# A change to a kernel

A Trainium2 kernel in raw Bass. Each change is traced through the code before it is run; then its result is given, and at the end why.

## The inputs

From the reference program:

~~~python
kernel_name = 'mk_adaln_d1_jaxref_r8_2d99ca'
_drawn_inputs = setup_inputs
def setup_inputs(seed: int=0):
    np.random.seed(seed)
    _w = jnp.asarray
    def _L0_attn_setup():
        import jax, jax.numpy as jnp
        import numpy as np
        B, S, D = (2, 256, 128)
        H = 16
        DK = 128
        DV = 128
        EPS = 1e-05
        key = jax.random.key(seed)
        k1, k2, k3, k4 = jax.random.split(key, 4)
        x = jax.random.normal(k1, (B, S, D), dtype=jnp.float32)
        Wq = jax.random.normal(k2, (DK, D), dtype=jnp.float32) * 0.02
        Wk = jax.random.normal(k3, (DK, D), dtype=jnp.float32) * 0.02
        Wv = jax.random.normal(k4, (DV, D), dtype=jnp.float32) * 0.02
        return {'x': x, 'Wq': Wq, 'Wk': Wk, 'Wv': Wv}
    _L0_attn_in = _L0_attn_setup()
    def _L0_ffn_setup():
        import jax, jax.numpy as jnp
        import numpy as np
        B, S, D, H, E, K = (2, 256, 128, 256, 8, 2)
        key = jax.random.key(seed)
        ks = jax.random.split(key, 8)
        s_in = 1.0 / np.sqrt(D)
        s_hid = 1.0 / np.sqrt(H)
        return {'x': jax.random.normal(ks[0], (B, S, D), dtype=jnp.float32), 'w1': jax.random.normal(ks[1], (E, D, H), dtype=jnp.float32) * s_in, 'b1': jax.random.normal(ks[2], (E, H), dtype=jnp.float32) * 0.01, 'w2': jax.random.normal(ks[3], (E, D, H), dtype=jnp.float32) * s_in, 'b2': jax.random.normal(ks[4], (E, H), dtype=jnp.float32) * 0.01, 'w3': jax.random.normal(ks[5], (E, H, D), dtype=jnp.float32) * s_hid, 'b3': jax.random.normal(ks[6], (E, D), dtype=jnp.float32) * 0.01, 'gate_w': jax.random.normal(ks[7], (D, E), dtype=jnp.float32) * s_in}
    _L0_ffn_in = _L0_ffn_setup()
    _L0_c = _w((lambda *s: np.random.randn(*s).astype(np.float32) * 0.05)(16, 128))
    _L0_wmod = _w((lambda *s: np.random.randn(*s).astype(np.float32) * 0.05)(128, 6 * 128) * 128 ** (-0.5))
    _d = {'L0_attn_x': _L0_attn_in['x'], 'L0_attn_Wq': _L0_attn_in['Wq'], 'L0_attn_Wk': _L0_attn_in['Wk'], 'L0_attn_Wv': _L0_attn_in['Wv'], 'L0_ffn_w1': _L0_ffn_in['w1'], 'L0_ffn_b1': _L0_ffn_in['b1'], 'L0_ffn_w2': _L0_ffn_in['w2'], 'L0_ffn_b2': _L0_ffn_in['b2'], 'L0_ffn_w3': _L0_ffn_in['w3'], 'L0_ffn_b3': _L0_ffn_in['b3'], 'L0_ffn_gate_w': _L0_ffn_in['gate_w'], 'L0_c': _L0_c, 'L0_wmod': _L0_wmod}
    _x0 = _d['L0_attn_x']
    _d['L0_attn_x'] = jax.random.normal(jax.random.fold_in(jax.random.key(seed), 1), (16, 512, 128), dtype=_x0.dtype)
    del _x0
    return _d
def setup_inputs(seed=0):
    import zlib
    import numpy as np
    out = dict(_drawn_inputs(seed))
    spreads = {}
    factors = {'L0_attn_Wq': 8.0,
     'L0_attn_Wk': 8.0,
     'L0_attn_Wv': 8.0,
     'L0_ffn_b1': 50.381,
     'L0_ffn_b2': 53.035,
     'L0_ffn_b3': 30.673}
    for name, (base, spread) in spreads.items():
        noise = np.random.default_rng([zlib.crc32(name.encode()), seed]).standard_normal(out[name].shape)
        drawn = base * np.exp(spread * noise) if base else spread * noise
        out[name] = jnp.asarray(drawn.astype(out[name].dtype))
    for name, factor in factors.items():
        out[name] = (out[name] * factor).astype(out[name].dtype)
    return out
~~~

## The kernel

This version passes the check below. Parts that the changes do not touch are left out, as marked.

~~~python
from contextlib import ExitStack
import numpy as np
import concourse.bass as bass
from concourse import mybir
F32 = mybir.dt.float32
BF16 = mybir.dt.bfloat16
F32R = mybir.dt.float32r
U32 = mybir.dt.uint32
I32 = mybir.dt.int32
ALU = mybir.AluOpType
ACT = mybir.ActivationFunctionType
AX_X = mybir.AxisListType.X
P = 128
NB, S, D = 16, 512, 128
# ... lines 15 to 17 left out
PARTS = 3
Q_SLOTS = ((0, 3, 0), (3, 2, 1), (5, 1, 2))
K_SLOTS = (0, 3), (3, 2), (5, 1)
ROWS = 6 * DK
HALF = 64
# ... lines 23 to 29 left out
MCOLS = 32
BUFS = 3
TT = S // P
E, HID = 8, 256
HC = HID // P
EPS = 1e-5
GROUPS = ((0, 12), (12, 16))
BLK = 512
BT = BLK // P
BLOCKS = [((last - first) * S * 2 + E * (BLK - 1)) // BLK for first, last in GROUPS]
CAPS = [(last - first) * S + BLK for first, last in GROUPS]
BASES = [sum(E * cap for cap in CAPS[:g]) for g in range(len(GROUPS))]
SPARE = sum(E * cap for cap in CAPS)
WIDE = D + 2
AT_W, AT_TOKEN = D, D + 1
IDLE_TOKEN = 2 * NB * S
IDLE = 16
IDLE_STEP = 2 * 2 * TT
# ... lines 48 to 53 left out
WCOPY = 4
TWO_ONES = 0x3F803F80
DMA = 16
# ... lines 57 to 70 left out
    order = [(what, f, 0) for f in range(2) for what in FRONT]
    for b in range(NB + 1):
        order += [u[1:] for u in misc_uses(b)]
    order += [
        ("z_turn", 14, 0), ("mean", 15, 0), ("h_turn", 14, 0), ("var", 15, 0), ("logits", 14, 0), ("pos", 14, 0),
        ("z_turn", 15, 0), ("h_turn", 15, 0), ("logits", 15, 0), ("pos", 15, 0), ("count", 1, 0),
    ]
    return {u: n for n, u in enumerate(order)}
MISC = misc_table()
def misc_index(what, b, g=0):
# ... lines 81 to 86 stand in the diff
    ctx = ExitStack()
    with ctx:
        def sb(name, shape, dt=F32):
            return ctx.enter_context(nc.sbuf_tensor(name, shape, dt))
        def sem(name):
            return ctx.enter_context(nc.semaphore(name))
        def dram(name, shape, dt=F32):
            return nc.dram_tensor(name, shape, dt, kind="Internal").ap()
        q_dram = dram("q_dram", [2, PARTS, DK, HEADS, G, TOK], BF16)
        k_dram = dram("k_dram", [2, PARTS, DK, HEADS, G, TOK], BF16)
        v_dram = dram("v_dram", [S, D])
        h_dram = dram("h_dram", [NB, D, S])
        o_dram = dram("o_dram", [2, P, 4, S])
        inv_dram = dram("inv_dram", [2, G, S])
        x2_dram = dram("x2_dram", [NB, S, D])
        mod_dram = dram("mod_dram", [NB, 3 * D])
        rows_dram = dram("rows_dram", [SPARE + IDLE * BLK, WIDE])
        y2_dram = dram("y2_dram", [IDLE_TOKEN + IDLE * BLK, D])
# ... lines 105 to 111 stand in the diff
        region = sb("region", [P, len(GROUPS), E])
        first_e = sb("first_e", [1, E, E])
        block_no = sb("block_no", [1, max(BLOCKS)])
        jump_base = sb("jump_base", [1, len(GROUPS), E])
        wq_sb = sb("wq_sb", [P, D])
        wk_sb = sb("wk_sb", [P, D])
        wv_sb = sb("wv_sb", [P, D])
        w3b_all = sb("w3b_all", [P, E, W3B])
        gw_sb = sb("gw_sb", [P, E])
        wmod_sb = sb("wmod_sb", [P, 6, D])
        c_sb = sb("c_sb", [P, NB])
        c_silu = sb("c_silu", [P, NB])
        mod = sb("mod", [P, 6, NB])
        mod_abs = sb("mod_abs", [P, 2, NB])
        mod_sign = sb("mod_sign", [P, 2, NB])
        mod_rows = sb("mod_rows", [NB, 3, D])
        bias_sb = sb("bias_sb", [P, 2 * HC + 1, E])
        v_land = sb("v_land", [P, HEADS * 4, DK])
# ... lines 130 to 140 stand in the diff
        k_f = sb("k_f", [P, S])
        v_f = sb("v_f", [P, TT, D])
        q_rest = sb("q_rest", [P, S])
        k_rest = sb("k_rest", [P, S])
        q_parts = sb("q_parts", [P, PARTS, S], BF16)
        k_parts = sb("k_parts", [P, PARTS, S], BF16)
        neg_max = sb("neg_max", [P, 2, 2, MCOLS // 2])
        max_rest = sb("max_rest", [P, 2, MCOLS // 2])
        max_parts = sb("max_parts", [P, 2, PARTS, MCOLS // 2], BF16)
        max_rows = sb("max_rows", [PARTS * MCOLS, P], BF16)
# ... lines 151 to 174 left out
        f_ve = sb("f_ve", [P, TT])
        f_rstd = sb("f_rstd", [P, TT])
# ... lines 177 to 179 left out
        rows = sb("rows", [P, 2, 2, TT, WIDE])
# ... lines 181 to 204 left out
        idle_at = [sb(f"idle_at{g}", [1, E], I32) for g in range(len(GROUPS))]
        passed = sb("passed", [1, max(BLOCKS), E])
        jumped = sb("jumped", [1, max(BLOCKS), E])
        block_e_f = sb("block_e_f", [1, max(BLOCKS)])
        block_at_f = sb("block_at_f", [1, max(BLOCKS)])
        block_e = [sb(f"block_e{g}", [1, max(BLOCKS)], I32) for g in range(len(GROUPS))]
        block_at = [sb(f"block_at{g}", [1, max(BLOCKS)], I32) for g in range(len(GROUPS))]
        w12_parts = sb("w12_parts", [P, E, 2, 2 * HID], F32R)
        Qt, Kt = [], []
        with ExitStack() as attention:
# ... lines 215 to 220 stand in the diff
        row_in = [sb(f"row_in{i}", [P, BT, WIDE]) for i in range(RING)]
        yt = sb("yt", [P, BLK])
        w12_cur = [sb(f"w12_cur{i}", [P, 2, 2 * HID], F32R) for i in range(2)]
        w3b_cur = [sb(f"w3b_cur{i}", [P, W3B]) for i in range(3)]
        ht_first = [sb(f"ht_first{i}", [P, BLK], F32R) for i in range(2)]
        ht_rest = [sb(f"ht_rest{i}", [P, BLK], F32R) for i in range(2)]
        y_rows = [sb(f"y_rows{i}", [P, BT, D]) for i in range(Y_RING)]
        gb_in = sb("gb_in", [P, 2, D])
        hidden = [probs[:, HC * i:HC * i + HC] for i in range(2)]
        gate_act = [probs[:, 4 + i] for i in range(2)]
# ... lines 231 to 249 left out
        s_clear_odd = sem("s_clear_odd")
        s_c_silu = sem("s_c_silu")
        s_mod_mm = sem("s_mod_mm")
        s_mod_chain = sem("s_mod_chain")
        s_mod = sem("s_mod")
        s_mod_turn = sem("s_mod_turn")
        s_mod_rows = sem("s_mod_rows")
        s_mod_stored = sem("s_mod_stored")
        s_bias_in = sem("s_bias_in")
        s_w3b = sem("s_w3b")
# ... lines 260 to 265 stand in the diff
        s_x_rstd = sem("s_x_rstd")
        s_x_shift = sem("s_x_shift")
        s_x_norm = sem("s_x_norm")
        s_h_stored = sem("s_h_stored")
        s_split_q = [sem(f"s_split_q{i}") for i in range(4)]
        s_split_k = [sem(f"s_split_k{i}") for i in range(4)]
        s_q_stored = sem("s_q_stored")
        s_k_stored = sem("s_k_stored")
        s_v_stored = sem("s_v_stored")
# ... lines 275 to 310 left out
        s_f_rstd = sem("s_f_rstd")
# ... lines 312 to 332 left out
        s_idle_row = sem("s_idle_row")
# ... lines 334 to 360 left out
        def has(b, first, last):
            return not isinstance(b, int) or first <= b <= last
# ... lines 363 to 374 left out
        def split(eng, src, rest, parts, done, k):
            eng.tensor_copy(parts[:, 0], src).then_inc(done[0], 1)
            eng.wait_ge(done[0], k + 1)
            eng.tensor_tensor(rest, src, parts[:, 0], ALU.subtract).then_inc(done[1], 1)
# ... lines 379 to 382 left out
        def set_ones(eng, buf, done):
            for first in (32, HALF + 32):
                eng.memset(Kt[buf][first:first + 32].rearrange("p n q -> p (n q)").bitcast(I32), TWO_ONES)\
                    .then_inc(done, 1)
        @block.sync
        def _(sp):
            sp.dma_start(x_in[:], x[0].rearrange("(t p) c -> p t c", p=P)).then_inc(s_x_in, DMA)
            for dst, src in (
                (wmod_sb[:].rearrange("p j c -> p (j c)"), wmod), (c_sb[:], cT),
# ... lines 392 to 397 stand in the diff
            def front_store(b, what):
                if what == "x_turn":
                    wait_apart(sp, s_misc_read, misc_index("x_turn", b) + 1)
                    sp.dma_start(h_dram[b], hT[:]).then_inc(s_h_stored, DMA)
                if what == "q":
                    sp.wait_ge(s_split_q[3], b + 1)
                    if b >= 2:
                        sp.wait_ge(s_q_landed[b % 2], b // 2 * LOADS * DMA)
                    for i in range(PARTS):
# ... lines 407 to 411 left out
                        sp.wait_ge(s_k_landed[b % 2], b // 2 * LOADS * DMA)
                    for i in range(PARTS):
                        sp.dma_start(k_dram[b % 2, i].rearrange("d n g s -> g d n s"),
                                     k_parts[:, i].rearrange("c (n s) -> c n s", s=TOK)).then_inc(s_k_stored, DMA)
                if what == "v":
                    sp.wait_ge(s_misc_read, misc_index("v", b) + 1)
                    sp.wait_ge(s_v_loaded, b * 4 * DMA)
                    sp.dma_start(v_dram.rearrange("(t p) c -> p t c", p=P), v_f[:]).then_inc(s_v_stored, DMA)
            def q_load(b):
# ... lines 421 to 426 stand in the diff
                        row = HALF * a + DK * slot
                        sp.dma_start(Qt[buf][row:row + DK * count].rearrange("r n q -> r (n q)"),
                                     q_dram[b % 2, part:part + 1, :, N8 * a:N8 * a + N8]
                                     .rearrange("i d n g s -> i d (n g s)")
                                     .broadcast_to([count, DK, N8 * S])).then_inc(s_q_landed[b % 2], DMA)
            def k_load(b):
                buf = b % BUFS
                if b >= BUFS:
                    sp.wait_ge(s_b, (b - BUFS + 1) * STEPS)
                elif b == 0:
# ... lines 437 to 440 left out
                for a in range(2):
                    for slot, count in K_SLOTS:
                        row = HALF * a + DK * slot
                        sp.dma_start(Kt[buf][row:row + DK * count].rearrange("r n q -> r (n q)"),
# ... lines 445 to 487 left out
            def mod_load(f):
                if f >= 2:
                    sp.wait_ge(s_h_row, 2 * (f - 1))
                elif f == 0:
# ... lines 492 to 494 left out
            def idle_fill(k):
                sp.wait_ge(s_idle_row, k + 2)
                first = SPARE + IDLE_STEP * P * k
                sp.dma_start(rows_dram[first:first + IDLE_STEP * P].rearrange("(p j) c -> p (j c)", p=P),
                             rows[:].rearrange("p f k t c -> p (f k t c)")).then_inc(s_idle_filled, DMA)
            def idle_store(g):
                sp.wait_ge(s_table, TABLE * (g + 1))
                for e in range(E):
                    at = sp.value_load(idle_at[g][0:1, e:e + 1], min_val=0, max_val=SPARE)
                    idle = SPARE + e * BLK
                    sp.dma_start(rows_dram[bass.ds(at, BLK)], rows_dram[idle:idle + BLK]).then_inc(s_idle, DMA)
# ... lines 506 to 510 left out
            def row_load(n):
# ... lines 512 to 514 left out
                at = sp.value_load(block_at[g][0:1, i:i + 1], min_val=0, max_val=SPARE + (IDLE - 1) * BLK)
                if n >= RING:
                    scattered(sp, n - RING)
                sp.dma_start(row_in[n % RING][:].rearrange("p t c -> p (t c)"),
                             rows_dram[bass.ds(at, BLK)].rearrange("(p t) c -> p (t c)", t=BT))\
# ... lines 520 to 576 left out
            def expert_load():
                for k, src in enumerate((w1, w2)):
                    sp.dma_start(w12_parts[:, :, 1, HID * k:HID * (k + 1)].bitcast(F32), src.rearrange("e i h -> i e h"))\
# ... lines 580 to 583 left out
                for k, src in enumerate((b1T, b2T)):
                    sp.dma_start(bias_sb[:, HC * k:HC * k + HC], src.rearrange("(c p) e -> p c e", p=P))\
# ... lines 586 to 628 left out
        def _(pool):
# ... lines 630 to 632 left out
            pool.memset(neg_half[:], -0.5).then_inc(s_const, 1)
# ... lines 634 to 663 left out
            def split_q(b):
                wait_apart(pool, s_misc_read, misc_index("q", b) + 1)
                if later(b):
                    wait_apart(pool, s_q_stored, b * PARTS * DMA)
                split(pool, q_f[:], q_rest[:], q_parts, s_split_q, b)
            def split_k(b):
                wait_apart(pool, s_misc_read, misc_index("k", b) + 1)
                if later(b):
                    wait_apart(pool, s_k_stored, b * PARTS * DMA)
                split(pool, k_f[:], k_rest[:], k_parts, s_split_k, b)
            def split_max(b, side):
                n = 2 * b + side
                pool.wait_ge(s_max, (n + 1) * STEPS // 2)
                if n:
                    pool.wait_ge(s_misc_full, misc_index("max_rows", (n - 1) // 2, (n - 1) % 2) + 1)
                split(pool, neg_max[:, side], max_rest[:], max_parts[:].rearrange("p a i n -> p i a n"), s_split_max, n)
            def relay_v(b, par):
                wait_apart(pool, s_v_loaded, (b + 1) * 4 * DMA)
# ... lines 682 to 690 stand in the diff
            def y_normal(b):
                pool.wait_ge(s_y_rstd, b + 1)
                if b:
                    pool.wait_ge(s_z, b)
                pool.tensor_tensor(y_scale[:], mod[:, 2, b:b + 1], y_rstd[:], ALU.mult).then_inc(s_y_scale, 1)
                pool.wait_ge(s_y_scale, b + 1)
                if b:
                    pool.wait_ge(s_misc_full, misc_index("z_turn", b - 1) + 1)
                pool.tensor_scalar(z[:], y[:], y_mean[:], y_scale[:], ALU.subtract, ALU.mult).then_inc(s_z, 1)
            def add_h(b):
                pool.wait_ge(s_back, (b + 1) * 6 * DMA)
                for a in range(2):
                    half = slice(S // 2 * a, S // 2 * (a + 1))
                    pool.tensor_tensor(attn[:, half].rearrange("p (j i s) -> p j i s", j=4, i=2),
                                       num[:, 2 * a:2 * a + 2].rearrange("p i (j s) -> p j i s", s=TOK),
                                       den_inv[:, half].rearrange("p (j i s) -> p j i s", j=4, i=2), ALU.mult)\
                        .then_inc(s_attn, 1)
                pool.wait_ge(s_attn, 2 * (b + 1))
                if later(b):
                    pool.wait_ge(s_z, b)
# ... lines 711 to 717 stand in the diff
                pool.wait_ge(s_mod_all[par], (f // 2 + 1) * DMA)
                pool.tensor_tensor(f_scaled[:], f_norm[:], mod_all[:, par, 1].unsqueeze(1).broadcast_to([P, TT, D]),
                                   ALU.mult).then_inc(s_f_scaled, 1)
                pool.wait_ge(s_f_scaled, f + 1)
                if f >= 2:
                    pool.wait_ge(s_scattered[par], 2 * TT * (f // 2) * DMA)
                else:
                    pool.wait_ge(s_idle_filled, IDLE * BLK // (IDLE_STEP * P) * DMA)
                for k in range(2):
                    pool.tensor_tensor(rows[:, par, k, :, 0:D], f_scaled[:],
                                       mod_all[:, par, 0].unsqueeze(1).broadcast_to([P, TT, D]), ALU.add)\
                        .then_inc(s_h_row, 1)
                tokens(f)
            def tokens(f):
                if f >= NB - 2:
                    pool.wait_ge(s_scattered[f % 2], 2 * TT * (f // 2) * DMA)
                for k in range(2):
                    pool.iota(rows[:, f % 2, k, :, AT_TOKEN].bitcast(I32), [[2 * P, TT]], base=2 * S * f + k,
                              channel_multiplier=2).then_inc(s_token, 1)
            def idle_rows(k):
                pool.wait_ge(s_idle_row, 1)
                if k:
                    pool.wait_ge(s_idle_filled, k * DMA)
                pool.iota(rows[:].rearrange("p f k t c -> p (f k t) c")[:, :, AT_TOKEN].bitcast(I32), [[1, IDLE_STEP]],
                          base=IDLE_TOKEN + IDLE_STEP * P * k, channel_multiplier=IDLE_STEP).then_inc(s_idle_row, 1)
            def front_hits(f):
                par = f % 2
                starts = f in (first for first, last in GROUPS)
# ... lines 746 to 748 left out
                pool.tensor_tensor(hits[:], pick[:, 0], pick[:, 1], ALU.add).then_inc(s_hits, 1)
# ... lines 750 to 754 left out
                for t in range(1, TT + 1):
                    pool.wait_ge(s_ahead, (TT + 1) * f + t)
                    to = ahead[:, par, t] if t < TT else in_all[:, group_of(f)]
                    pool.tensor_tensor(to, ahead[:, par, t - 1], hits[:, t - 1], ALU.add).then_inc(s_ahead, 1)
                pool.wait_ge(s_ahead, (TT + 1) * (f + 1))
            def front_slots(f):
# ... lines 761 to 766 left out
                pool.tensor_copy(rows[:, par, :, :, AT_W], score[:]).then_inc(s_w_col, 1)
# ... lines 768 to 771 left out
            def scatter(f, k):
                for t in range(TT):
                    pool.indirect_dma_start(rows_dram, bass.IndirectOffsetOnAxis(ap=slot[:, k, t:t + 1], axis=0),
                                            rows[:, f % 2, k, t], None).then_inc(s_scattered[f % 2], DMA)
            def stage(b, par):
# ... lines 777 to 788 left out
                if has(b, 1, NB - 3):
                    split_q(b + 2)
                if has(b, 2, NB + 1):
                    add_h(b - 2)
                if has(b, 1, NB - 3):
                    split_k(b + 2)
                if b in (1, 2):
                    idle_rows(2 * b - 1)
                if has(b, 0, NB - 1):
                    split_max(b, 0)
                if b == 2:
                    expert_bias()
# ... lines 801 to 808 stand in the diff
                    y_power(b - 2)
                if b == NB:
                    y_normal(b - 2)
# ... lines 812 to 827 stand in the diff
                for t in range(BT):
                    pool.indirect_dma_start(y2_dram,
                                            bass.IndirectOffsetOnAxis(
                                                ap=row_in[n % RING][:, t, AT_TOKEN:AT_TOKEN + 1].bitcast(U32), axis=0),
                                            y_rows[n % Y_RING][:, t], None).then_inc(s_y_scattered[n % Y_RING], DMA)
            def piece(n):
                steps = {
                    0: lambda: scatter(NB - 3, 1), 2: lambda: front_power(NB - 2), 3: lambda: tokens(NB - 2),
                    6: lambda: tokens(NB - 1), 9: lambda: y_power(NB - 1), 15: lambda: front_power(NB - 1),
# ... lines 837 to 845 left out
        def _(dve):
# ... lines 847 to 851 left out
            def modulation():
# ... lines 853 to 856 left out
                link(dve.tensor_scalar(scales, scales, 1.0, None, ALU.add))
                link(dve.tensor_scalar(mod_sign[:], gates, 0.0, 2.0, ALU.is_ge, ALU.mult))
                link(dve.tensor_scalar(mod_sign[:], mod_sign[:], 1.0, None, ALU.subtract))
                link(dve.tensor_tensor(mod_abs[:], mod_sign[:], gates, ALU.mult))
                link(dve.tensor_scalar(mod_abs[:], mod_abs[:], 0.25, None, ALU.max))
                dve.tensor_tensor(gates, mod_sign[:], mod_abs[:], ALU.mult).then_inc(s_mod, 1)
                dve.wait_ge(s_mod_turn, 1)
                dve.tensor_copy(mod_rows[:].rearrange("b j c -> b (j c)"), bank[1][0:NB, 0:3 * D]).then_inc(s_mod_rows, 1)
            def aggregate(st, mv, ve, k, s_st, s_mv, s_ve):
                wait_apart(dve, s_st, TT * (k + 1))
                for t in range(TT):
# ... lines 868 to 885 stand in the diff
                side = g // 2
                if r % 8 == 0 and h == 0 and b >= 1:
                    dve.wait_ge(s_split_max[3], 2 * b + side - 1)
                a, n = head(g, h)
                m = b * STEPS + 4 * r + h
                col = 4 * (n % 4) + c
                dve.wait_ge(s_a, m + 1)
                dve.tensor_reduce(neg_max[:, side, a, col:col + 1], score_a[m % 3][:],
                                  AX_X, ALU.max, negate=True).then_inc(s_max, 1)
# ... lines 895 to 899 left out
            def add_h(b):
                dve.wait_ge(s_back, (b + 1) * 6 * DMA)
                for a in range(2):
                    half = slice(S // 2 * a, S // 2 * (a + 1))
                    dve.tensor_tensor(attn[:, half].rearrange("p (j i s) -> p j i s", j=4, i=2),
                                       num[:, 2 * a:2 * a + 2].rearrange("p i (j s) -> p j i s", s=TOK),
                                       den_inv[:, half].rearrange("p (j i s) -> p j i s", j=4, i=2), ALU.mult)\
# ... lines 907 to 910 left out
                dve.tensor_tensor(y[:], attn[:], h_back[:], ALU.add).then_inc(s_y, 1)
            def front_hits(f):
                par = f % 2
                starts = f in (first for first, last in GROUPS)
# ... lines 915 to 917 left out
                dve.tensor_tensor(hits[:], pick[:, 0], pick[:, 1], ALU.add).then_inc(s_hits, 1)
# ... lines 919 to 923 left out
                for t in range(1, TT + 1):
                    dve.wait_ge(s_ahead, (TT + 1) * f + t)
                    to = ahead[:, par, t] if t < TT else in_all[:, group_of(f)]
                    dve.tensor_tensor(to, ahead[:, par, t - 1], hits[:, t - 1], ALU.add).then_inc(s_ahead, 1)
                dve.wait_ge(s_ahead, (TT + 1) * (f + 1))
            def end_stats(b):
                dve.wait_ge(s_y, b + 1)
                dve.bn_stats(y_stats[:], y[:]).then_inc(s_y_stats, 1)
                wait_apart(dve, s_y_stats, b + 1)
                dve.bn_aggr(y_mv[:], y_stats[:]).then_inc(s_y_mv, 1)
# ... lines 934 to 940 left out
            def end_square(b):
                dve.wait_ge(s_y_dev, b + 1)
                dve.tensor_tensor(y_dev2[:], y_dev[:], y_dev[:], ALU.mult).then_inc(s_y_dev2, 1)
                dve.wait_ge(s_y_dev2, b + 1)
                dve.tensor_tensor(y_sq[:], y_dev2[:], y_mv[:, 1:2], ALU.add).then_inc(s_y_sq, 1)
            def end_var(b):
                dve.wait_ge(s_misc_full, misc_index("var", b) + 1)
                dve.tensor_scalar(y_ve[:], misc[:, 0:1], EPS, None, ALU.add).then_inc(s_misc_read, 1)
            def end_shift(b):
# ... lines 950 to 952 left out
                dve.tensor_tensor(y_scale[:], mod[:, 2, bass.ds(b, 1)], y_rstd[:], ALU.mult).then_inc(s_y_scale, 1)
                dve.wait_ge(s_y_scale, b + 1)
                dve.scalar_tensor_tensor(y_shift[:], y_mean[:], -1.0, y_scale[:], ALU.mult, ALU.mult)\
                    .then_inc(s_y_shift, 1)
            def end_x2(b):
# ... lines 958 to 962 left out
                dve.tensor_tensor(x2_out[:].rearrange("p t c -> p (t c)"), misc[:],
                                  x_back[:].rearrange("p t c -> p (t c)"), ALU.add).then_inc(s_misc_read, 1)
            def front_x2(f, tiles):
                dve.wait_ge(s_misc_read, misc_index("z_turn", f) + 1)
                for t in tiles:
                    dve.bn_stats(f_stats[:, t], x2_out[:, t]).then_inc(s_f_stats, 1)
            def front_sums(f):
                if f:
                    dve.wait_ge(s_f_norm, TT * f)
                aggregate(f_stats, f_mv, f_ve, f, s_f_stats, s_f_mv, s_f_ve)
            def front_rows(f):
# ... lines 974 to 976 left out
                dve.tensor_tensor(f_scaled[:], f_norm[:], mod_all[:, par, 1].unsqueeze(1).broadcast_to([P, TT, D]),
                                  ALU.mult).then_inc(s_f_scaled, 1)
                dve.wait_ge(s_f_scaled, f + 1)
                dve.wait_ge(s_scattered[par], 2 * TT * (f // 2) * DMA)
                dve.tensor_tensor(rows[:, par, 0, :, 0:D], f_scaled[:],
                                  mod_all[:, par, 0].unsqueeze(1).broadcast_to([P, TT, D]), ALU.add).then_inc(s_h_row, 1)
            def front_shift2(f):
                dve.wait_ge(s_f_rstd, f + 1)
                dve.scalar_tensor_tensor(f_shift[:], f_mv[:, :, 0], -1.0, f_rstd[:], ALU.mult, ALU.mult).then_inc(s_f_shift, 1)
# ... lines 986 to 999 left out
            def front_best(f, k):
                if k == 0:
                    dve.wait_ge(s_tied, f + 1)
                    dve.tensor_tensor(coded[:], tied[:], code8[:].unsqueeze(1).unsqueeze(1).broadcast_to([P, 2, TT, E]),
                                      ALU.mult).then_inc(s_coded, 1)
                dve.wait_ge(s_coded, 2 * f + 1 + k)
                dve.tensor_reduce(best[:, k], coded[:, k], AX_X, ALU.max).then_inc(s_best, 1)
            def front_pick(f, k):
# ... lines 1008 to 1012 left out
                if k == 0:
                    dve.wait_ge(s_pick, 2 * f + 1)
                    dve.scalar_tensor_tensor(coded[:, 1], pick[:, 0], -2.0 * E, coded[:, 1], ALU.mult, ALU.add)\
# ... lines 1016 to 1022 left out
            def front_score(f):
                dve.wait_ge(s_gap_exp, f + 1)
                dve.tensor_scalar(gap_sum[:], gap_exp[:], 1.0, None, ALU.add).then_inc(s_score, 1)
# ... lines 1026 to 1030 left out
                dve.tensor_tensor(score[:, 1], gap_exp[:], score[:, 0], ALU.mult).then_inc(s_score, 1)
            def front_place(f):
                dve.wait_ge(s_misc_full, misc_index("pos", f) + 1)
                dve.tensor_tensor(placed[:], pick[:], misc[:, 0:TT * E].rearrange("p (t e) -> p t e", e=E)
                                  .unsqueeze(1).broadcast_to([P, 2, TT, E]), ALU.mult).then_inc(s_misc_read, 1)
# ... lines 1036 to 1038 left out
                dve.tensor_reduce(slot_f[:], placed[:], AX_X, ALU.add).then_inc(s_slot_f, 1)
            def table(g):
# ... lines 1041 to 1052 left out
                put(dve.tensor_scalar(n_i[:], n_f[:], float(BLK - 1), None, ALU.add))
                put(dve.tensor_scalar(blocks_i[:], n_i[:], 9, None, ALU.logical_shift_right))
                put(dve.tensor_copy(blocks_f[:], blocks_i[:]))
                put(dve.tensor_tensor(upto_all[:], first_e[:], blocks_f[:].unsqueeze(1).broadcast_to([1, E, E]), ALU.mult))
                put(dve.tensor_reduce(upto[:], upto_all[:], AX_X, ALU.add))
                put(dve.scalar_tensor_tensor(jump[:], blocks_f[:], -float(BLK), jump_base[:, g], ALU.mult, ALU.add))
                put(dve.tensor_tensor(passed[:, 0:nb], block_no[:, 0:nb].unsqueeze(2).broadcast_to([1, nb, E]),
                                      upto[:].unsqueeze(1).broadcast_to([1, nb, E]), ALU.is_ge))
                put(dve.tensor_reduce(block_e_f[:, 0:nb], passed[:, 0:nb], AX_X, ALU.add))
                put(dve.tensor_scalar(block_e_f[:, 0:nb], block_e_f[:, 0:nb], float(E - 1), None, ALU.min))
                put(dve.tensor_copy(block_e[g][:, 0:nb], block_e_f[:, 0:nb]))
                put(dve.tensor_tensor(jumped[:, 0:nb], passed[:, 0:nb], jump[:].unsqueeze(1).broadcast_to([1, nb, E]),
                                      ALU.mult))
                put(dve.tensor_reduce(block_at_f[:, 0:nb], jumped[:, 0:nb], AX_X, ALU.add))
                put(dve.scalar_tensor_tensor(block_at_f[:, 0:nb], block_no[:, 0:nb], float(BLK), block_at_f[:, 0:nb],
                                             ALU.mult, ALU.add))
                put(dve.tensor_scalar(block_at[g][:, 0:nb], block_at_f[:, 0:nb], float(BASES[g]), None, ALU.add))
                assert step[0] == TABLE * (g + 1)
            def side(b, r, h):
# ... lines 1072 to 1093 left out
                if has(b, 2, NB + 1):
                    if (r, h) == (2, 0):
                        end_inv(b - 2)
                    if (r, h) == (7, 0):
                        end_stats(b - 2)
                    if (r, h) == (9, 0):
                        end_mean(b - 2)
                    if (r, h) == (9, 3):
                        end_square(b - 2)
                    if (r, h) == (11, 1):
# ... lines 1104 to 1116 stand in the diff
                    expert_rest(r - 5)
            def stage(b, par):
                for r in range(QUADS):
                    for h in range(4):
                        side(b, r, h)
                        if has(b, 0, NB - 1):
# ... lines 1123 to 1132 stand in the diff
                dve.tensor_tensor(w12_parts[:, :, 1, at], w12_parts[:, :, 1, at].bitcast(F32),
# ... lines 1134 to 1147 stand in the diff
                    1: lambda: end_inv(NB - 1), 2: lambda: (end_x2(NB - 2), front_x2(NB - 2, range(TT)), front_sums(NB - 2)),
                    5: lambda: (front_shift2(NB - 2), add_h(NB - 1), end_stats(NB - 1)),
                    7: lambda: (front_rows(NB - 2), end_mean(NB - 1), end_square(NB - 1)), 9: lambda: end_var(NB - 1),
                    10: lambda: (front_choice(NB - 2), front_hits(NB - 2)),
                    12: lambda: (front_score(NB - 2), front_place(NB - 2), end_shift(NB - 1)),
                    15: lambda: (end_x2(NB - 1), front_x2(NB - 1, range(TT)), front_sums(NB - 1)), 18: lambda: front_shift2(NB - 1),
                    20: lambda: front_rows(NB - 1),
                    22: lambda: (front_choice(NB - 1), front_hits(NB - 1)),
                    24: lambda: (front_score(NB - 1), front_place(NB - 1)), 25: lambda: table(1),
                }
# ... lines 1158 to 1168 left out
            def gate(n, c):
# ... lines 1170 to 1173 left out
                dve.scalar_tensor_tensor(hidden[n % 2][:, c], up_value[c][:], w3b_cur[n % 3][:, AT_B2 + c:AT_B2 + c + 1],
                                         gate_act[c], ALU.add, ALU.mult).then_inc(s_hid, 1)
            def weigh(n):
# ... lines 1177 to 1179 left out
                dve.tensor_tensor(y_rows[n % Y_RING][:], y_bank[:].rearrange("p (t c) -> p t c", t=BT),
                                  row_in[n % RING][:, :, AT_W:AT_W + 1].broadcast_to([P, BT, D]), ALU.mult)\
                    .then_inc(s_y_row, 1)
            def finish(b):
# ... lines 1184 to 1186 left out
                dve.tensor_tensor(y_sum, y2_in[:, b % 2, :, 0], y2_in[:, b % 2, :, 1], ALU.add).then_inc(s_y_sum, 1)
# ... lines 1188 to 1190 left out
                dve.tensor_tensor(y_gated, y_sum, gb_in[:, b % 2].unsqueeze(1).broadcast_to([P, TT, D]), ALU.mult)\
# ... lines 1192 to 1195 left out
                dve.tensor_tensor(y_out[:, b % 2], y_gated, x2_in[:, b % 2], ALU.add).then_inc(s_fin, 1)
# ... lines 1197 to 1214 left out
        def _(act):
            act.wait_ge(s_w, 6 * DMA)
            act.activation(c_silu[:], c_sb[:], ACT.Silu).then_inc(s_c_silu, 1)
            def evacuate(what, b, g=0):
                act.wait_ge(s_misc_full, misc_index(what, b, g) + 1)
                if what == "x_turn":
                    if later(b):
                        act.wait_ge(s_h_stored, b * DMA)
                    ins = act.activation(hT[:], misc[:], ACT.Identity, bias=mod[:, 0, bass.ds(b, 1)],
                                         scale=mod[:, 1, bass.ds(b, 1)])
# ... lines 1225 to 1234 left out
                        act.wait_ge(s_v_stored, b * DMA)
                    ins = act.activation(v_f[:].rearrange("p t c -> p (t c)"), misc[:], ACT.Copy)
                if what == "max_rows":
                    if g or later(b):
                        act.wait_ge(s_max_moved, (2 * b + g) * MOVES * DMA)
                    ins = act.activation(max_rows[:], misc_bf[0:PARTS * MCOLS, 0:P], ACT.Copy)
                if what == "h_turn":
                    if later(b):
                        act.wait_ge(s_misc_full, misc_index("logits", b - 1) + 1)
                    ins = act.activation(h2T[:], misc[:], ACT.Copy)
# ... lines 1245 to 1256 stand in the diff
                    act.wait_ge(s_misc_full, misc_index("z_turn", b - 1) + 1)
                act.activation(z[:], y[:], ACT.Identity, bias=y_shift[:], scale=y_scale[:]).then_inc(s_z, 1)
            def max_move(b, side):
                act.wait_ge(s_misc_read, misc_index("max_rows", b, side) + 1)
                for a in range(2):
                    row, at = HALF * a + ROWS, PARTS * MCOLS // 2 * a
                    act.dma_start(Qt[b % BUFS][row:row + PARTS, 4 * side:4 * side + 4]
                                  .rearrange("i n (c p) -> i (n c) p", p=P),
                                  max_rows[at:at + PARTS * MCOLS // 2]).then_inc(s_max_moved, DMA)
            def exps(b, j, halfway):
# ... lines 1267 to 1282 left out
            def front_gap(f):
# ... lines 1284 to 1286 left out
                act.activation(gap_exp[:], top_gap[:], ACT.Exp, scale=-1.0).then_inc(s_gap_exp, 1)
            def expert_first(i):
                act.wait_ge(s_expert_w, (2 + HC) * DMA)
                at = slice(E // WCOPY * i, E // WCOPY * (i + 1))
                act.activation(w12_parts[:, at, 0], w12_parts[:, at, 1].bitcast(F32), ACT.Copy).then_inc(s_w_first, 1)
            def front_norm2(f, tiles):
# ... lines 1293 to 1295 left out
                for t in tiles:
                    act.activation(f_norm[:, t], x2_out[:, t], ACT.Identity, bias=f_shift[:, t:t + 1],
                                   scale=f_rstd[:, t:t + 1]).then_inc(s_f_norm, 1)
            def stage(b, par):
# ... lines 1300 to 1322 left out
                for r in range(QUADS):
# ... lines 1324 to 1326 left out
                    elif r >= LAG and has(b, 0, NB - 1):
# ... lines 1328 to 1349 left out
            def row_copy(f):
                act.wait_ge(s_h_row, 2 * f + 1)
                act.activation(rows[:, f % 2, 1, :, 0:D], rows[:, f % 2, 0, :, 0:D], ACT.Copy).then_inc(s_h_row, 1)
            def first(n):
# ... lines 1354 to 1371 left out
            def silu(n, c):
# ... lines 1373 to 1377 left out
                act.activation(gate_act[c], up_gate[c][:], ACT.Silu, bias=w3b_cur[n % 3][:, AT_B1 + c:AT_B1 + c + 1])\
                    .then_inc(s_act, 1)
            def out_bias(n):
# ... lines 1381 to 1383 left out
                act.activation(yt[:], yt_bank[:], ACT.Identity, bias=w3b_cur[n % 3][:, AT_B3:AT_B3 + 1]).then_inc(s_yt, 1)
# ... lines 1385 to 1388 left out
            first(0)
            first(1)
            for c in range(HC):
                silu(0, c)
            for n in range(N_BLOCKS):
                if n:
                    out_bias(n - 1)
                if n + 2 < N_BLOCKS:
                    first(n + 2)
# ... lines 1398 to 1405 left out
        def _(pe):
# ... lines 1407 to 1412 left out
            def fill(what, b, g=0):
# ... lines 1414 to 1416 left out
                if what == "x_turn":
                    pe.wait_ge(s_x_norm, TT * (b + 1))
                    for t in range(TT):
                        ins = pe.transpose(misc[:, P * t:P * t + P], x_norm[:, t], ident[:])
# ... lines 1421 to 1441 left out
                if what == "h_turn":
                    pe.wait_ge(s_h_row, 2 * b + 1)
                    for t in range(TT):
                        ins = pe.transpose(misc[:, P * t:P * t + P], rows[:, b % 2, 0, t, 0:D], ident[:])
# ... lines 1446 to 1458 left out
            def pass_a(b, r, h):
                g, c = r // 4, r % 4
                a, n = head(g, h)
                first = HALF * a
# ... lines 1463 to 1468 left out
                pe.matmul(score_a[m % 3][:], Qt[b % BUFS][first:first + ROWS, n, P * c:P * c + P],
                          Kt[b % BUFS][first:first + ROWS, n], start=True, stop=True).then_inc(s_a, 1)
            def pass_b(b, j, k):
                g, c = j // 4, j % 4
                a, n = head(g, k ^ 1)
                first = HALF * a
# ... lines 1475 to 1479 left out
                pe.matmul(score_b[m % 3][:], Kt[b % BUFS][first:first + ROWS + PARTS, n, P * c:P * c + P],
                          Qt[b % BUFS][first:first + ROWS + PARTS, n], start=True, stop=True).then_inc(s_b, 1)
# ... lines 1482 to 1538 left out
            def up(n, c):
# ... lines 1540 to 1546 left out
                for k, to in enumerate((up_gate[c], up_value[c])):
                    at = slice(HID * k + P * c, HID * k + P * c + P)
                    pe.matmul(to[:], w[:, 0, at], ht_first[n % 2][:], start=True, stop=False)
                    pe.matmul(to[:], w[:, 0, at], ht_rest[n % 2][:], start=False, stop=False)
                    ins = pe.matmul(to[:], w[:, 1, at], ht_first[n % 2][:], start=False, stop=True)
# ... lines 1552 to 1604 left out
~~~

## The check

Each version is built for the chip and then run in the instruction-level simulator with its race detector on. The run must end, and the outputs must be finite and agree with the reference within bounds. A version can fail by a data race, a semaphore race, a deadlock, NaN or inf, wrong values, a read of memory that it has not written, or a refusal by the build. The simulator fills memory that was never written with NaN and refuses most reads of bytes that still belong to an earlier tile.

## Change 1, to the kernel above

~~~diff
--- before.py
+++ after.py
@@ -81,6 +81,8 @@
     return MISC[(what, b, g)]
 def group_of(f):
     return 0 if f < GROUPS[0][1] else 1
+def x_group(b):
+    return min(b, 3)
 def head(group, h):
     return h % 2, 2 * group + h // 2
 def build(nc, x, wqT, wkT, wvT, w1, b1T, w2, b2T, w3, b3, gate_w, cT, wmod, out):
@@ -105,7 +107,7 @@
         ident = sb("ident", [P, P])
         ident_bf = sb("ident_bf", [P, P], BF16)
         mean_mat = sb("mean_mat", [P, P])
-        neg_half = sb("neg_half", [P, TT])
+        neg_half = sb("neg_half", [P, NB * TT])
         code8 = sb("code8", [P, E])
         before = sb("before", [P, P])
         ones = sb("ones", [P, P])
@@ -130,11 +132,11 @@
         Vt = sb("Vt", [P, 2, HEADS * 4, 2 * DK])
         probs = sb("probs", [P, 8, S])
         x_in = sb("x_in", [P, TT, D])
-        x_stats = sb("x_stats", [P, TT, 6])
-        x_mv = sb("x_mv", [P, TT, 2])
-        x_ve = sb("x_ve", [P, TT])
-        x_rstd = sb("x_rstd", [P, TT])
-        x_shift = sb("x_shift", [P, TT])
+        x_stats = sb("x_stats", [P, 2, TT, 6])
+        x_mv = sb("x_mv", [P, NB * TT, 2])
+        x_ve = sb("x_ve", [P, NB * TT])
+        x_rstd = sb("x_rstd", [P, NB * TT])
+        x_shift = sb("x_shift", [P, NB * TT])
         x_norm = sb("x_norm", [P, TT, D])
         hT = sb("hT", [P, S])
         q_f = sb("q_f", [P, S])
@@ -215,6 +217,8 @@
             for i in range(BUFS):
                 Qt.append(attention.enter_context(nc.sbuf_tensor(f"Qt{i}", [P, N8, S], BF16)))
                 Kt.append(attention.enter_context(nc.sbuf_tensor(f"Kt{i}", [P, N8, S], BF16)))
+        x_first = [t[:].rearrange("p n q -> p (n q)").bitcast(F32).rearrange("p (b t c) -> p b t c", t=TT, c=D)
+                   for t in (Qt[1], Kt[1], Qt[2], Kt[2])]
         y2_in = sb("y2_in", [P, 2, TT, 2, D])
         x2_in = sb("x2_in", [P, 2, TT, D])
         y_out = sb("y_out", [P, 2, TT, D])
@@ -260,6 +264,7 @@
         s_misc_full = sem("s_misc_full")
         s_misc_read = sem("s_misc_read")
         s_x_in = sem("s_x_in")
+        s_x_first = [sem(f"s_x_first{i}") for i in range(4)]
         s_x_stats = sem("s_x_stats")
         s_x_mv = sem("s_x_mv")
         s_x_ve = sem("s_x_ve")
@@ -392,6 +397,10 @@
                 (wq_sb[:], wqT), (wk_sb[:], wkT), (wv_sb[:], wvT), (gw_sb[:], gate_w),
             ):
                 sp.dma_start(dst, src).then_inc(s_w, DMA)
+            for i in range(4):
+                low = 1 if i == 0 else 0
+                sp.dma_start(x_first[i][:, low:4].rearrange("p b t c -> p (b t) c"),
+                             x[4 * i + low:4 * i + 4].rearrange("b (t p) c -> p (b t) c", p=P)).then_inc(s_x_first[i], DMA)
             def x_load(b):
                 wait_apart(sp, s_x_norm, TT * b)
                 sp.dma_start(x_in[:], x[b].rearrange("(t p) c -> p t c", p=P)).then_inc(s_x_in, DMA)
@@ -421,6 +430,8 @@
                 buf = b % BUFS
                 if b >= BUFS:
                     sp.wait_ge(s_b, (b - BUFS + 1) * STEPS)
+                elif b:
+                    sp.wait_ge(s_x_mv, NB * TT)
                 sp.wait_ge(s_q_stored, (b + 1) * PARTS * DMA)
                 for a in range(2):
                     for slot, count, part in Q_SLOTS:
@@ -682,9 +693,10 @@
                 if later(b, 2):
                     wait_apart(pool, s_pv, (b - 1) * QUADS)
                 pool.tensor_copy(Vt[:, par, :, 0:DK], v_land[:]).then_inc(s_v_relaid, 1)
-            def x_power(b):
-                pool.wait_ge(s_x_ve, b + 1)
-                pool.tensor_tensor(x_rstd[:], x_ve[:], neg_half[:], ALU.pow).then_inc(s_x_rstd, 1)
+            def x_power(first, last):
+                at = slice(TT * first, TT * last)
+                pool.wait_ge(s_x_ve, x_group(first) + 1)
+                pool.tensor_tensor(x_rstd[:, at], x_ve[:, at], neg_half[:, at], ALU.pow).then_inc(s_x_rstd, 1)
             def y_power(b):
                 pool.wait_ge(s_misc_read, misc_index("var", b) + 1)
                 pool.tensor_tensor(y_rstd[:], y_ve[:], neg_half[:, 0:1], ALU.pow).then_inc(s_y_rstd, 1)
@@ -711,7 +723,7 @@
                 pool.tensor_tensor(y[:], attn[:], h_back[:], ALU.add).then_inc(s_y, 1)
             def front_power(f):
                 pool.wait_ge(s_f_ve, f + 1)
-                pool.tensor_tensor(f_rstd[:], f_ve[:], neg_half[:], ALU.pow).then_inc(s_f_rstd, 1)
+                pool.tensor_tensor(f_rstd[:], f_ve[:], neg_half[:, 0:TT], ALU.pow).then_inc(s_f_rstd, 1)
             def front_rows(f):
                 par = f % 2
                 pool.wait_ge(s_f_norm, TT * (f + 1))
@@ -801,8 +813,6 @@
                 if b == 0:
                     split_q(2)
                     split_k(2)
-                if has(b, 0, NB - 4):
-                    x_power(b + 3)
                 if has(b, 3, NB):
                     front_hits(b - 3)
                 if has(b, 2, NB + 1):
@@ -812,16 +822,18 @@
                 if has(b, 3, NB):
                     front_slots(b - 3)
                     scatter(b - 3, 0)
-            x_power(0)
-            pool.wait_ge(s_x_rstd, 1)
+            x_power(0, 1)
+            x_power(1, 2)
+            x_power(2, 3)
+            split_q(1)
+            split_k(1)
+            pool.memset(rows[:], 0.0).then_inc(s_idle_row, 1)
+            pool.wait_ge(s_idle_row, 1)
+            pool.wait_ge(s_x_mv, NB * TT)
             set_ones(pool, 1, s_clear_odd)
             set_ones(pool, 2, s_clear_odd)
             pool.wait_ge(s_clear_odd, 4)
-            x_power(1)
-            split_q(1)
-            split_k(1)
-            x_power(2)
-            pool.memset(rows[:], 0.0).then_inc(s_idle_row, 1)
+            x_power(3, NB)
             over_stages(pool, stage)
             def scatter_y(n):
                 pool.wait_ge(s_y_row, n + 1)
@@ -868,18 +880,28 @@
                     dve.bn_aggr(mv[:, t], st[:, t]).then_inc(s_mv, 1)
                 dve.wait_ge(s_mv, TT * (k + 1))
                 dve.tensor_scalar(ve[:], mv[:, :, 1], EPS, None, ALU.add).then_inc(s_ve, 1)
-            def front_stats(b, tiles):
-                if tiles[0] == 0:
-                    dve.wait_ge(s_x_in, (b + 1) * DMA)
-                    if b >= 2:
-                        dve.wait_ge(s_x_norm, TT * b)
-                for t in tiles:
-                    dve.bn_stats(x_stats[:, t], x_in[:, t]).then_inc(s_x_stats, 1)
-            def front_shift(b):
-                dve.wait_ge(s_x_rstd, b + 1)
-                if b:
-                    dve.wait_ge(s_x_norm, TT * b)
-                dve.scalar_tensor_tensor(x_shift[:], x_mv[:, :, 0], -1.0, x_rstd[:], ALU.mult, ALU.mult)\
+            def front_stats(b):
+                if b == 0:
+                    dve.wait_ge(s_x_in, DMA)
+                else:
+                    dve.wait_ge(s_x_first[b // 4], DMA)
+                if b >= 2:
+                    dve.wait_ge(s_x_mv, TT * (b - 1))
+                src = x_in if b == 0 else x_first[b // 4][:, b % 4]
+                for t in range(TT):
+                    dve.bn_stats(x_stats[:, b % 2, t], src[:, t]).then_inc(s_x_stats, 1)
+            def front_sum(b):
+                dve.wait_ge(s_x_stats, TT * (b + 1))
+                for t in range(TT):
+                    dve.bn_aggr(x_mv[:, TT * b + t], x_stats[:, b % 2, t]).then_inc(s_x_mv, 1)
+            def front_variance(first, last):
+                at = slice(TT * first, TT * last)
+                dve.wait_ge(s_x_mv, TT * last)
+                dve.tensor_scalar(x_ve[:, at], x_mv[:, at, 1], EPS, None, ALU.add).then_inc(s_x_ve, 1)
+            def front_shift(first, last):
+                at = slice(TT * first, TT * last)
+                dve.wait_ge(s_x_rstd, x_group(first) + 1)
+                dve.scalar_tensor_tensor(x_shift[:, at], x_mv[:, at, 0], -1.0, x_rstd[:, at], ALU.mult, ALU.mult)\
                     .then_inc(s_x_shift, 1)
             def maximum(b, r, h):
                 g, c = r // 4, r % 4
@@ -1104,13 +1126,8 @@
                         end_var(b - 2)
                     if (r, h) == (13, 1) and b < NB:
                         end_shift(b - 2)
-                if has(b, 0, NB - 4):
-                    if r == 4 and h in (0, 2):
-                        front_stats(b + 3, (h, h + 1))
-                    if (r, h) == (5, 0):
-                        aggregate(x_stats, x_mv, x_ve, b + 3, s_x_stats, s_x_mv, s_x_ve)
-                    if (r, h) == (13, 3):
-                        front_shift(b + 3)
+                if b == 0 and (r, h) == (8, 0):
+                    front_shift(3, NB)
                 if b == NB and (r, h) == (4, 0):
                     table(0)
                 if b == NB and r in (5, 6) and h == 0:
@@ -1123,10 +1140,6 @@
                             maximum(b, r, h)
                     if r == 15 and has(b, 2, NB - 1):
                         end_x2(b - 2)
-            def front_start(b):
-                front_stats(b, range(TT))
-                aggregate(x_stats, x_mv, x_ve, b, s_x_stats, s_x_mv, s_x_ve)
-                front_shift(b)
             def expert_rest(k):
                 dve.wait_ge(s_w_first, WCOPY)
                 at = slice(HID * k, HID * (k + 1))
@@ -1134,14 +1147,27 @@
                                   w12_parts[:, :, 0, at].bitcast(F32), ALU.subtract).then_inc(s_w_rest, 1)
             dve.memset(pv_bank[:], 0.0).then_inc(s_clear, 1)
             set_ones(dve, 0, s_clear)
-            front_start(0)
+            front_stats(0)
+            front_sum(0)
+            front_variance(0, 1)
+            front_shift(0, 1)
             modulation()
             dve.wait_ge(s_misc_read, misc_index("q", 0) + 1)
             split(dve, q_f[:], q_rest[:], q_parts, s_split_q, 0)
             dve.wait_ge(s_misc_read, misc_index("k", 0) + 1)
             split(dve, k_f[:], k_rest[:], k_parts, s_split_k, 0)
-            front_start(1)
-            front_start(2)
+            for b in (1, 2):
+                front_stats(b)
+                front_sum(b)
+                front_variance(b, b + 1)
+            front_stats(3)
+            front_shift(1, 2)
+            front_shift(2, 3)
+            for b in range(4, NB):
+                front_stats(b)
+                front_sum(b - 1)
+            front_sum(NB - 1)
+            front_variance(3, NB)
             over_stages(dve, stage)
             def piece(n):
                 steps = {
@@ -1245,12 +1271,13 @@
                 ins.then_inc(s_misc_read, 1)
             def front_norm(b, tiles):
                 if tiles[0] == 0:
-                    act.wait_ge(s_x_shift, b + 1)
+                    act.wait_ge(s_x_in, (b + 1) * DMA)
+                    act.wait_ge(s_x_shift, x_group(b) + 1)
                     if later(b):
                         act.wait_ge(s_misc_full, misc_index("x_turn", b - 1) + 1)
                 for t in tiles:
-                    act.activation(x_norm[:, t], x_in[:, t], ACT.Identity, bias=x_shift[:, t:t + 1],
-                                   scale=x_rstd[:, t:t + 1]).then_inc(s_x_norm, 1)
+                    act.activation(x_norm[:, t], x_in[:, t], ACT.Identity, bias=x_shift[:, TT * b + t:TT * b + t + 1],
+                                   scale=x_rstd[:, TT * b + t:TT * b + t + 1]).then_inc(s_x_norm, 1)
             def end_z(b):
                 act.wait_ge(s_y_shift, b + 1 if b < NB - 1 else NB - 1)
                 if later(b):
~~~

### Trace

1. Hunks in order.
- `x_group(b)` is added, returning `min(b, 3)`.
- `neg_half` grows to [P, 64].
- `x_stats` becomes [P, 2, TT, 6]; `x_mv`, `x_ve`, `x_rstd` and `x_shift` get one column per batch and tile (64).
- `x_first` is four fp32 views over `Qt[1]`, `Kt[1]`, `Qt[2]`, `Kt[2]`.
- Four semaphores `s_x_first` are added.
- SP issues four DMAs into `x_first`.
- `q_load` waits `s_x_mv` at 64 for b = 1, 2.
- Pool's `x_power(first, last)` works on a column range; `front_power` slices `neg_half`.
- `x_power` leaves the Pool stage. The Pool preamble is reordered, with `set_ones` after a wait on `s_x_mv`.
- DVE gets `front_stats`, `front_sum`, `front_variance` and `front_shift`. Its stage keeps only `front_shift(3, NB)`, and its preamble computes all statistics.
- ACT's `front_norm` waits `s_x_in` directly and reads columns `TT * b + t`.

2. View shape. One `Qt` row is N8 * S bf16. If N8 is 8 (its line is left out, but `head` gives n = 2 * group + h // 2 and each half has its own n range), that is 4096 * 2 = 8192 bytes, or 2048 fp32, which is 4 batches of TT * D = 512. The view is therefore [P, 4, 4, 128]. `x_first[i][:, low:4]` has 12 or 16 rows of 128. The source `x[4i+low:4i+4]` has batch step 65536 and t step 16384, so (b t) merges exactly. Batch index b sits at `x_first[b // 4][:, b % 4]`, as `front_stats` reads it. Slot 0 of view 0 is unwritten; is it read? Batch 0 takes `x_in`, so no.

3. The `attention` stack has been closed when the views are built. Is `t[:]` still usable? `Qt[buf][...]` in `q_load` and `Kt[buf]` in `set_ones` are sliced after that point too, and the views only form addresses. The buffers laid over this space (`row_in`, `w12_cur`, `ht_first` and others) belong to the expert phase. Their protection against attention reads starts far later than the statistics.

4. Can b be a register in `min(b, 3)` or in the new slice bounds? `has` allows a non-int. However, `misc_index` returns `MISC[(what, b, g)]` directly, a dictionary with int keys, and `Qt[b % BUFS]` indexes a Python list. Stages are therefore unrolled with ints, and `x_group` yields 0, 1, 2, 3, 3, and so on.

5. Who else touches the borrowed bytes?
- Pool `set_ones(pool, 1/2)` now follows `pool.wait_ge(s_x_mv, NB * TT)`.
- `q_load(1)` and `q_load(2)` take `elif b: sp.wait_ge(s_x_mv, NB * TT)`.
- `k_load(1)` and `k_load(2)` have a wait in left-out lines. They also wait for stored K rows, and the printed code raises `s_clear_odd` only behind the `s_x_mv` wait. Does the hidden branch wait on it? The loads overwrite rows 32 to 47, which `set_ones` writes, so the passing version had to order them after `s_clear_odd`. That order now carries the statistics too.
- `max_move` writes `Qt` rows 48 to 50 only after maxima of scores from loaded Q, hence after `q_load`.

6. Does `s_x_mv` = 64 cover all reads? Each `front_sum(b)` adds 4; sixteen give 64. `front_sum(15)` first waits `s_x_stats` at 64, so every `bn_stats` has completed. Each of those from batch 1 on followed `s_x_first[b // 4]` at 16, one DMA per semaphore, so the DMA writes are ordered as well. The Trainium skill's DMA page says only the full 16 means the data landed, and that is the value waited for.

7. `x_stats` ring of two.
- Stats(2) waits 4 on `s_x_mv`: sum(0) has finished with half 0.
- Stats(3) waits 8: sum(1) is done.
- Then stats(4) waits 12 (sum 2 done), and sum(3) waits `s_x_stats` 16.
- Stats(5) waits 16, and sum(3) stands ahead of it.
- Last trip: stats(15) waits 56, with sum(13) issued on the trip before. Then sum(14), then sum(15).

No half is overwritten early and no wait looks ahead. At sum(3) the counter may read up to 20; its increments come from the single DVE queue, which the Trainium skill's TensorE page calls strict FIFO, so 16 includes stats(3).

8. Variance, power and shift counts. `front_variance` runs for (0,1), (1,2), (2,3), (3,16), so `s_x_ve` = 1 to 4. `x_power` waits `x_group(first) + 1` = 1, 2, 3, 4 in the same order, giving `s_x_rstd` 1 to 4. `front_shift` waits 1, 2, 3, 4 and gives `s_x_shift` 1 to 4. Shift reads `x_mv` columns that its own variance already waited for. `x_power(2, 3)` may write columns 8 to 11 while shift(1, 2) reads 4 to 7; these are disjoint.

9. ACT. `front_norm(b)` waits `s_x_in` at 16(b+1) and `s_x_shift` at `x_group(b) + 1`. Formerly the DVE saw `x_in` first; does ACT now hold that order? Its own wait does. `x_load(b+1)` is issued only after `s_x_norm` reaches 4(b+1), so one load is in flight and its increments cannot meet an earlier wait. Is `x_in` of batch 0 replaced while the DVE reads it? Norm 0 follows shift 0, which follows stats 0. Since every batch has its own columns, the removed DVE waits on `s_x_norm` protected nothing that remains. `x_rstd` reaches ACT in order through the DVE's shift.

10. Deadlock at the start. DVE runs stats(0), sum, variance, then shift(0, 1), which needs Pool's first `x_power`, at the head of Pool's list. `modulation` and the splits of batch 0 need PE and ACT on front 0 only. Then variance(1) and (2) are issued before shift(1, 2) needs `s_x_rstd` 2. Pool's `x_power(1, 2)` and `x_power(2, 3)` come before `split_q(1)`, so neither waits for a fill of front 1. The remaining statistics need only early DMAs, so the DVE reaches 64 without help from later SP work.

11. Does moving `split_q(1)` and `split_k(1)` ahead of `set_ones` make a cycle? They need front 1 evacuated, which needs `x_in` of batch 1 and shift 2, plus `s_q_stored` and `s_k_stored` of batch 0. `k_load(1)` waits for `s_k_stored` of batch 1, which follows `split_k(1)`, so SP cannot usefully reach it earlier. `q_load(1)` likewise needs stored parts of batch 1. SP's exact preamble is left out, but both dependencies point forward. Pool's `x_power(3, NB)` needs the DVE preamble, which is free. DVE at stage 0 (8, 0) finds `s_x_rstd` 4 coming from before Pool's stages. The former batch-3 shift stood at (13, 3), so ACT receives it at an earlier place in DVE order.

12. `rows` memset raises `s_idle_row` to 1 as before. The added wait at 1 meets that increment. `idle_rows` and `idle_fill` keep their counts, and no printed writer of `rows` precedes it.

13. Operands. `neg_half[:, at]` is 52 wide for (3, NB), equal to `x_ve[:, at]`. Pool touches SBUF only. `front_power` uses 0:TT, matching `f_ve`. SBUF grows by 96 + 480 + 4 * 240 = 1536 bytes per partition, a small growth whose total cannot be formed from the printed lines. Four more semaphores also leave an unseen total under the limit unproved, though no printed count suggests trouble.

14. Weighing: no fault follows from a printed line. The riskiest new access is the early DMA into `Kt[1]` and `Kt[2]` against `set_ones` and the K loads. It is closed by `pool.wait_ge(s_x_mv, NB * TT)` ahead of `set_ones`, with `sp.wait_ge(s_x_mv, NB * TT)` closing the Q side. Remaining doubt lies in left-out SP order and space. The forecast is a pass.

Verdict before the run: it passes the check (chance of passing: 86 in 100).

### Result

The version passed the check. It also gave the right result on a Trainium2 chip.

## Why change 1 passed

A near version failed with a data race:

~~~text
RaceCondition: Serialization hazard (Pool instruction with Q7 core 2 writing SBUF partitions 32-47 then Pool instruction with Q7 core 0 writing SBUF partitions 32-47): the earlier instruction is Pool instruction #38 and engine Pool is only synchronized with Pool instructions through #36 when the current instruction issues; two Q7 cores both reading, or both writing, the same 16 SBUF partitions at the same time can corrupt data and hang the Pool engine (seen on trn2 hardware). Make the Pool engine wait for the earlier instruction's completion before it issues the current one.
Earlier instruction:
[cut]
~~~

From that version to this one:

~~~diff
--- before.py
+++ after.py
@@ -829,4 +829,5 @@
             split_k(1)
             pool.memset(rows[:], 0.0).then_inc(s_idle_row, 1)
+            pool.wait_ge(s_idle_row, 1)
             pool.wait_ge(s_x_mv, NB * TT)
             set_ones(pool, 1, s_clear_odd)
~~~

The easiest break is in Pool's preamble. `pool.memset(rows[:], 0.0)` starts at partition 0, so Q7 core 2 writes partitions 32-47. Next comes `set_ones(pool, 1, s_clear_odd)`, whose first memset starts at partition 32, so core 0 writes those same partitions. The buffers differ, yet two cores write one group of 16 partitions.

The near version lacked only `pool.wait_ge(s_idle_row, 1)`. Its message names core 2, then core 0, on 32-47, with Pool synchronized only through #36 while the earlier instruction is #38. The one added line waits on the `rows` memset's own increment and the hazard is gone, so #38 is that memset; the gap of two fits as well, since the last operation of `split_k(1)`, #37, has no wait behind it either. `pool.wait_ge(s_x_mv, NB * TT)` waits on DVE increments, and the DVE raises them without having waited for that memset or anything behind it, so the wait says nothing about that memset. The added wait meets the increment the memset itself raises. Afterwards `pool.wait_ge(s_clear_odd, 4)` holds `x_power(3, NB)`, which starts at partition 0 again.

Before change 1, `pool.wait_ge(s_x_rstd, 1)` stood before `set_ones`, and the `rows` memset came after `pool.wait_ge(s_clear_odd, 4)`, so the pair never met in this order.

The write-against-write rule comes from the message. The Trainium skill's GPSIMD page supplies the ground: consecutive Pool instructions are no barrier between cores. The borrowed `Qt`/`Kt` space is kept by `pool.wait_ge(s_x_mv, NB * TT)` and `sp.wait_ge(s_x_mv, NB * TT)`.

The trace in hindsight. The forecast was right. Steps 5 to 8 carried it: the borrowed bytes, 64 on `s_x_mv`, the two-deep `x_stats` ring and the counts 1 to 4 all recount correctly, as do the 1536 bytes of step 13. The gap is step 12: it noted that the added wait "meets that increment" but did not ask which partitions each Q7 core writes, so the line that keeps the version right went unexplained. Step 14 ranked the K-side DMA as riskiest instead. The K-load order in steps 5 and 11, the SP preamble in step 11 and the space and semaphore totals in step 13 rested on left-out lines; the simulator pass and the chip run settle that this version builds and ends with right values.

To carry over. When Pool instructions are reordered, compare their start partitions even if their buffers differ: where the starts differ and the partitions overlap, look for a Pool wait or an explicit drain that covers the earlier instruction's completion, such as the wait here on its own semaphore, since a wait on another engine's counter need not cover it.
